# A change to a kernel

A Trainium2 kernel in raw Bass. Each change is traced through the code before it is run; then its result is given, and at the end why.

## The inputs

From the reference program:

~~~python
kernel_name = 'mk_macaron_d1_jaxref_r8_1a7ed7'
~~~

The reference program's inputs, by name, type and shape:

~~~text
L0_attn_hidden_states: float32 [4, 256, 256]
L0_attn_Wqkv: float32 [768, 256]
L0_attn_Wo: float32 [256, 256]
L0_attn_q_norm_w: float32 [256]
L0_attn_k_norm_w: float32 [256]
L0_attn_w0: float32 [4, 64, 64]
L0_attn_w1: float32 [4, 64, 64]
L0_attn_w2: float32 [4, 64, 64]
L0_attn_lr_w: float32 [12, 256]
L0_attn_lr_b: float32 [12]
L0_attn_qk_scale: float32 [256, 2]
L0_attn_qk_offset: float32 [256, 2]
L0_attn_ttt_norm_w: float32 [64]
L0_ffn_topk_idx: int32 [2, 128, 4]
L0_ffn_topk_weight: float32 [2, 128, 4]
L0_ffn_gate_weight: float32 [16, 176, 256]
L0_ffn_up_weight: float32 [16, 176, 256]
L0_ffn_down_weight: float32 [16, 256, 176]
~~~

## The kernel

This version passes the check below. Parts that the changes do not touch are left out, as marked.

~~~python
import math
from contextlib import ExitStack
import concourse.bass as bass
from concourse import mybir
F32 = mybir.dt.float32
BF16 = mybir.dt.bfloat16
I32 = mybir.dt.int32
ALU = mybir.AluOpType
ACT = mybir.ActivationFunctionType
AX = mybir.AxisListType
P = 128
B, S, D = 4, 256, 256
H, HD = 16, 16
NH, FD = 4, 64
E, I, TOPK = 16, 176, 4
DK = D // P
FT = E * I // P
NPAIR = NH // 2
VPAD = 16
NPAR = 6 * D + FD + 3 * NH
MASKED = -1.0e30
BASE_LR_INV = 0.001 + math.log(-math.expm1(-0.001))
ORDER = [(1, 0), (1, 1), (2, 0), (0, 0), (2, 1), (0, 1), (3, 0), (3, 1)]
NT = len(ORDER)
def unit_heads(t, u):
    return [2 * u, 2 * u + 1, 8 + 2 * u, 9 + 2 * u] if t == 0 else [2 * u, 2 * u + 1]
KV_SLOT = {1: 0, 2: 1, 0: 0, 3: 1}
UNITS = [4 if t == 0 else 8 for _, t in ORDER]
UBASE = [sum(UNITS[:n]) for n in range(NT + 1)]
def schedule():
    ffn = [[("G", f), ("G1", f)] + sum(
        ([("F", f, i)] + ([("D", f, i - 1)] if i else []) for i in range(FT)), [])
        + [("D", f, FT - 1), ("FE", f)] for f in range(2)]
    steps = [("L", 0), ("G", 0), ("P1", 0), ("G1", 0), ("P2", 0), ("C",), ("N", 0), ("N2", 0)]
    ffn1, ffn2 = ffn[0][2:], ffn[1]
    steps += ffn1[:8]
    ffn1 = ffn1[8:]
    steps += [("P3", 0), ("P4", 0)]
    for n in range(NT + 1):
        last, here, nxt = n - 1 >= 0, n < NT, n + 1 < NT
        misc = ([("L", n + 1)] if nxt else []) + ([("O0", n - 1), ("O1", n - 1)] if last else []) + ([("P1", n + 1)] if nxt else []) \
            + ([("Ta", n)] if here else []) + ([("O2", n - 1)] if last else []) \
            + ([("P2", n + 1)] if nxt else []) + ([("O3", n - 1)] if last else []) \
            + ([("Tb", n)] if here else []) + ([("N", n + 1)] if nxt else []) \
            + ([("Tc1", n)] if here else []) + ([("N2", n + 1), ("P3", n + 1)] if nxt else []) \
            + ([("Tc2", n)] if here else []) + ([("P4", n + 1)] if nxt else []) \
            + ([("Tc3", n)] if here else [])
        fill = []
        if n < 2:
            k = len(ffn1) // 3 if n == 0 else len(ffn1)
            fill, ffn1 = ffn1[:k], ffn1[k:]
        if n == 6:
            at = misc.index(("O3", n - 1)) + 1
            fill = [None] * 22 + ffn2[:14]
            ffn2 = ffn2[14:]
        if n == 7:
            fill, ffn2 = ffn2[:24], ffn2[24:]
        if n == 8:
            fill, ffn2 = ffn2, []
        units = UNITS[n] if here else 1
        slots = []
        for u in range(units):
            slots.append([])
        out = []
        for u in range(units):
            a = misc[len(misc) * u // units:len(misc) * (u + 1) // units]
            f = [x for x in fill[len(fill) * u // units:len(fill) * (u + 1) // units] if x]
            mix = []
            while a or f:
                if a:
                    mix.append(a.pop(0))
                if f:
                    mix.append(f.pop(0))
                if len(f) > len(a):
                    mix.append(f.pop(0))
            if here:
                half = len(mix) // 2
                out += [("S", n, u)] + mix[:half] + [("T", n, u)] + mix[half:] + [("V", n, u)]
            else:
                out += mix
        steps += out
    return steps
SCHEDULE = schedule()
def build(nc, x_d, wff_d, wqkv_d, wo_d, w02_d, w1_d, idx_d, topw_d, par_d, ident_d, mask_d, small_d, expand_d,
          out_d):
    ctx = ExitStack()
    with ctx:
        def sb(name, shape, dt=F32):
            return ctx.enter_context(nc.sbuf_tensor(name, shape, dt))
        def bank(name, dt=F32, n=512):
            return ctx.enter_context(nc.psum_tensor(name, [P, n], dt))
        def sem(name):
            return ctx.enter_context(nc.semaphore(name))
# ... lines 94 to 100 left out
        identb = sb("identb", [P, P], BF16)
        mask = sb("mask", [P, 3 * P], BF16)
        cosw = sb("cosw", [P, 2, 512])
        sinw = sb("sinw", [P, 2, 512])
        halfc = sb("halfc", [P, 16])
# ... lines 106 to 108 left out
        INIT = 2
        trig = small[:, 0:48].rearrange("p (t k d) -> p t k d", t=2, k=3)
# ... lines 111 to 119 left out
        coef3 = sb("coef3", [P, 2, 3 * E], BF16)
        coefT = sb("coefT", [3 * E, 2 * P], BF16)
        coefx = sb("coefx", [P, FT, 2 * P])
# ... lines 123 to 152 left out
        ss8 = sb("ss8", [P, 2 * NH])
        nrm = sb("nrm", [P, 2 * NH])
# ... lines 155 to 170 left out
        expand = pST[:].rearrange("p a b -> p (a b)").bitcast(BF16)[0:3 * E, 0:FT * P]
# ... lines 172 to 174 left out
        aS = sb("aS", [P, D])
# ... lines 176 to 190 left out
        ttw, yS = tt, tt
        yT = sb("yT", [P, DK, P])
        GU = [bank("GU0"), bank("GU1")]
        DN = bank("DN")
        SC = bank("SC")
        PT = bank("PT")
        OT = bank("OT")
        X = bank("X")
        Y = bank("Y")
        qknw, scl, off = par[:, 0:512], par[:, 512:1024], par[:, 1024:1536]
        ttw_w, lrb = par[:, 1536:1536 + FD], par[:, 1536 + FD:NPAR]
        l_x = [sem(f"l_x{b}") for b in range(B)]
        l_route, l_par, l_small, l_ident, l_mask = (sem(n) for n in ("l_route", "l_par", "l_small", "l_ident", "l_mask"))
# ... lines 204 to 206 left out
        zeroed, consts, masks_ready, trig_ready = sem("zeroed"), sem("consts"), sem("masks_ready"), sem("trig_ready")
        coef_ready, coefT_psum, coefT_ready, coefx_psum, coefx_ready = (
            sem(n) for n in ("coef_ready", "coefT_psum", "coefT_ready", "coefx_psum", "coefx_ready"))
        dve_chain, act_chain, pool_chain = sem("dve_chain"), sem("act_chain"), sem("pool_chain")
        fstats, frstd, fxn_ready, fxT_psum, fxT_ready = (sem(n) for n in ("fstats", "frstd", "fxn_ready", "fxT_psum", "fxT_ready"))
        gu_ready, fth_ready, gated, h_ready, down_done, ffn_added = (
            sem(n) for n in ("gu_ready", "fth_ready", "gated", "h_ready", "down_done", "ffn_added"))
        ln_stats, ln_rstd, xn_ready, xnT_psum, xnT_ready, qkv_ready = (
            sem(n) for n in ("ln_stats", "ln_rstd", "xn_ready", "xnT_psum", "xnT_ready", "qkv_ready"))
        ss_ready, rqk_ready, th_ready, silu_ready, qk_scaled, qkv_sb, ez_ready, rz_ready, lr_ready = (
            sem(n) for n in ("ss_ready", "rqk_ready", "th_ready", "silu_ready", "qk_scaled", "qkv_sb", "ez_ready",
                             "rz_ready", "lr_ready"))
        f_ready, rope_ready, sqf_ready, ss8_ready, nrm_ready, fn_ready = (
            sem(n) for n in ("f_ready", "rope_ready", "sqf_ready", "ss8_ready", "nrm_ready", "fn_ready"))
        fT_psum, qkT_psum, fT_ready, qkT_ready, fvT_psum, fvT_ready = (
            sem(n) for n in ("fT_psum", "qkT_psum", "fT_ready", "qkT_ready", "fvT_psum", "fvT_ready"))
        scores_ready, nmax_ready, exp_done, pT_psum, pT_ready, pv_done = (
            sem(n) for n in ("scores_ready", "nmax_ready", "exp_done", "pT_psum", "pT_ready", "pv_done"))
        oS_ready, o_psum, attn_ready, y_ready, yT_psum, yT_ready, wo_psum, x2_ready = (
            sem(n) for n in ("oS_ready", "o_psum", "attn_ready", "y_ready", "yT_psum", "yT_ready", "wo_psum", "x2_ready"))
        ta_psum, ta_ready, grads_ready, dd_ready, tb_psum, w_updated = (
            sem(n) for n in ("ta_psum", "ta_ready", "grads_ready", "dd_ready", "tb_psum", "w_updated"))
        gq_psum, tq_ready, hq_ready, oi_psum, sqo_ready, ss4_ready, r4_ready, tt_ready, ttw_ready = (
            sem(n) for n in ("gq_psum", "tq_ready", "hq_ready", "oi_psum", "sqo_ready", "ss4_ready", "r4_ready",
                             "tt_ready", "ttw_ready"))
        def heads(ap, n, w):
            return ap.rearrange("p (n w) -> p n w", n=n, w=w)
        def spread(ap, n, w):
            return ap.unsqueeze(2).broadcast_to([P, n, w])
        def w_old(n):
            b, t = ORDER[n]
            return INIT if t == 0 else KV_SLOT[b]
        block = ctx.enter_context(nc.Block())
        @block.sync
        def _(sp):
            sp.dma_start(xs[:, 1], x_d[1].rearrange("(t p) d -> p t d", p=P)).then_inc(l_x[1], 16)
            sp.dma_start(ident[:], ident_d).then_inc(l_ident, 16)
            sp.dma_start(xs[:, 0], x_d[0].rearrange("(t p) d -> p t d", p=P)).then_inc(l_x[0], 16)
            sp.dma_start(wqkv[:], wqkv_d).then_inc(l_wqkv, 16)
            sp.dma_start(par[:], par_d.partition_broadcast(P)).then_inc(l_par, 16)
            sp.dma_start(small[:], small_d).then_inc(l_small, 16)
            sp.dma_start(idx_i[:], idx_d).then_inc(l_route, 16)
            sp.dma_start(topw[:], topw_d).then_inc(l_route, 16)
            sp.dma_start(expand, expand_d.bitcast(BF16)).then_inc(l_expand, 16)
            sp.dma_start(wff[:, 0:2, :], wff_d[:, 0:2, :]).then_inc(l_wff[0], 16)
            sp.dma_start(maskf[:], mask_d).then_inc(l_mask, 16)
            sp.wait_ge(zeroed, 3)
            for h in range(NH):
                p, a = h // 2, h % 2
                rows = slice(FD * a, FD * a + FD)
                sp.dma_start(w02[rows, INIT, p, :, FD * a:FD * a + FD], w02_d[h]).then_inc(l_init, 16)
                sp.dma_start(w1oh[rows, INIT, p, FD * a:FD * a + FD], w1_d[h, 0]).then_inc(l_init, 16)
                sp.dma_start(w1ho[rows, INIT, p, FD * a:FD * a + FD], w1_d[h, 1]).then_inc(l_init, 16)
            for i in range(1, FT // 2):
                sp.dma_start(wff[:, 2 * i:2 * i + 2, :], wff_d[:, 2 * i:2 * i + 2, :]).then_inc(l_wff[i], 16)
                if i == 2:
                    sp.dma_start(wo[:], wo_d).then_inc(l_wo, 16)
                    for b in (2, 3):
                        sp.dma_start(xs[:, b], x_d[b].rearrange("(t p) d -> p t d", p=P)).then_inc(l_x[b], 16)
            for n, (b, t) in enumerate(ORDER):
                if b:
                    sp.wait_ge(x2_ready, n + 1)
                    sp.dma_start(out_d[b, t * P:(t + 1) * P, :], xs[:, b, t]).then_inc(stored, 16)
            sp.wait_ge(ffn_added, 2)
            sp.dma_start(out_d[0].rearrange("(t p) d -> p t d", p=P), xs[:, 0]).then_inc(stored, 16)
            sp.wait_ge(stored, 16 * 7)
        @block.gpsimd
        def _(pool):
            links = [0]
            def link(ins):
                links[0] += 1
                ins.then_inc(pool_chain, 1)
                pool.wait_ge(pool_chain, links[0])
            pool.memset(w02[:], 0.0).then_inc(zeroed, 1)
            pool.memset(w1oh[:], 0.0).then_inc(zeroed, 1)
            pool.memset(w1ho[:], 0.0).then_inc(zeroed, 1)
            pool.memset(vS[:, :, :, D:D + VPAD], 0.0).then_inc(consts, 1)
            link(pool.memset(halfc[:, 0:8], -0.5))
            link(pool.memset(halfc[:, 8:16], 0.5))
            pool.wait_ge(l_par, 16)
            pool.wait_ge(l_small, 16)
            link(pool.tensor_scalar(qknw[:, 0:D], qknw[:, 0:D], HD ** -0.5, None, ALU.mult))
            link(pool.tensor_scalar(scl, scl, 0.5, None, ALU.mult))
            link(pool.tensor_scalar(lrb, lrb, BASE_LR_INV, None, ALU.add))
            nw = qknw.rearrange("p (h k d) -> p h k d", k=2, d=8)
            for t in range(2):
                co = cosw[:, t].rearrange("p (h k d) -> p h k d", k=2, d=8)
                si_ = sinw[:, t].rearrange("p (h k d) -> p h k d", k=2, d=8)
                for k in range(2):
                    def angle(a):
                        return trig[:, t, a].unsqueeze(1).broadcast_to([P, 2 * H, 8])
                    pool.tensor_tensor(co[:, :, k], nw[:, :, k], angle(0), ALU.mult)
                    last = pool.tensor_tensor(si_[:, :, k], nw[:, :, 1 - k], angle(1 + k), ALU.mult)
            last.then_inc(trig_ready, 1)
            for step in SCHEDULE:
                kind, n = step[0], step[1] if len(step) > 1 else 0
                if kind == "L":
                    s = n % 2
                    pool.wait_ge(ln_stats, n + 1)
                    link(pool.tensor_scalar(lve[:, s:s + 1], lmv[:, s, 1:2], 1e-5, None, ALU.add))
                    pool.tensor_tensor(lrs[:, s:s + 1], lve[:, s:s + 1], halfc[:, 0:1], ALU.pow).then_inc(ln_rstd, 1)
                elif kind == "G":
                    pool.wait_ge(fstats, n + 1)
                    link(pool.tensor_scalar(fve[:], fmv[:, :, 1], 1e-5, None, ALU.add))
                    pool.tensor_tensor(frs[:], fve[:], halfc[:, 0:2], ALU.pow).then_inc(frstd, 1)
                elif kind == "F":
                    i = step[2]
                    m = n * FT + i
                    pool.wait_ge(gated, m + 1)
                    if m >= 3:
                        pool.wait_ge(down_done, m - 2)
                    if m == 0:
                        pool.wait_ge(coefx_ready, FT // 2)
                    pool.tensor_tensor(fh[:, m % 3], fb[:, m % 2], coefx[:, i], ALU.mult).then_inc(h_ready, 1)
                elif kind == "P2":
                    s, t = n % 2, ORDER[n][1]
                    pool.wait_ge(ss_ready, n + 1)
                    link(pool.tensor_scalar(msqk[:, s], ssqk[:, s], 1.0 / D, 1e-6, ALU.mult, ALU.add))
                    pool.tensor_tensor(rqk[:, s], msqk[:, s], halfc[:, 0:2], ALU.pow).then_inc(rqk_ready, 1)
                    pool.wait_ge(silu_ready, n + 1)
                    if n >= 1:
                        pool.wait_ge(fn_ready, n)
                        pool.wait_ge(rope_ready, n)
                    link(pool.tensor_tensor(f1[:], s2[:], scl, ALU.mult))
                    pool.tensor_tensor(f2[:], f1[:], off, ALU.add).then_inc(f_ready, 1)
                    pool.wait_ge(qk_scaled, n + 1)
                    pool.wait_ge(f_ready, n + 1)
                    if n == 0:
                        pool.wait_ge(trig_ready, 1)
                    pool.tensor_tensor(rp1[:], qks[:], cosw[:, t], ALU.mult)
                    src = qks[:].rearrange("p (h k d) -> p h k d", k=2, d=8)
                    dst = rp2.rearrange("p (h k d) -> p h k d", k=2, d=8)
                    tab = sinw[:, t].rearrange("p (h k d) -> p h k d", k=2, d=8)
                    pool.tensor_tensor(dst[:, :, 0], src[:, :, 1], tab[:, :, 0], ALU.mult)
                    link(pool.tensor_tensor(dst[:, :, 1], src[:, :, 0], tab[:, :, 1], ALU.mult))
                    pool.tensor_tensor(rope[:], rp1[:], rp2, ALU.add).then_inc(rope_ready, 1)
                elif kind == "N":
                    s = n % 2
                    pool.wait_ge(ss8_ready, n + 1)
                    pool.tensor_tensor(nrm[:], ss8[:], halfc[:, 8:16], ALU.pow).then_inc(nrm_ready, 1)
                    pool.wait_ge(rz_ready, n + 1)
                    link(pool.tensor_tensor(lz[:, 0], ez[:], rz[:], ALU.mult))
                    link(pool.tensor_tensor(lz[:, 1], lz[:, 0], lz[:, 0], ALU.mult))
                    link(pool.tensor_scalar(lz[:, 2], lz[:, 1], 1 / 17, 1 / 15, ALU.mult, ALU.add))
                    for j, c in enumerate([13, 11, 9, 7, 5, 3, 1]):
                        link(pool.tensor_tensor(lz[:, 3 + 2 * j], lz[:, 2 + 2 * j], lz[:, 1], ALU.mult))
# ... lines 353 to 355 left out
                    link(pool.tensor_tensor(lr[:, s], lz[:, 18], z[:, 2], ALU.add))
                    pool.tensor_scalar(lrh[:, s], lr[:, s, NH:2 * NH], 0.5, None, ALU.mult).then_inc(lr_ready, 1)
                elif kind == "Ta":
                    s = n % 2
                    pool.wait_ge(grads_ready, n + 1)
                    pool.wait_ge(lr_ready, n + 1)
                    if n >= 1:
# ... lines 363 to 371 left out
                elif kind == "Tc2":
                    pool.wait_ge(ss4_ready, n + 1)
                    link(pool.tensor_scalar(ms4[:], ss4[:], 1.0 / FD, 1e-6, ALU.mult, ALU.add))
                    pool.tensor_tensor(r4[:], ms4[:], halfc[:, 0:NH], ALU.pow).then_inc(r4_ready, 1)
                elif kind == "Tc3":
                    pool.wait_ge(tt_ready, n + 1)
                    pool.tensor_tensor(heads(ttw[:], NH, FD), heads(tt[:], NH, FD),
                                       ttw_w.unsqueeze(1).broadcast_to([P, NH, FD]), ALU.mult).then_inc(ttw_ready, 1)
                elif kind == "O1":
                    pool.wait_ge(attn_ready, n + 1)
                    pool.wait_ge(ttw_ready, n + 1)
                    pool.tensor_tensor(yS[:], aS[:], ttw[:], ALU.add).then_inc(y_ready, 1)
        @block.scalar
        def _(act):
            links = [0]
            def link(ins):
                links[0] += 1
                ins.then_inc(act_chain, 1)
                act.wait_ge(act_chain, links[0])
            for step in SCHEDULE:
                kind, n = step[0], step[1] if len(step) > 1 else 0
                if kind == "C":
                    for i in range(0, FT // 2, 2):
                        act.wait_ge(coefx_psum, i + 1)
                        act.activation(coefx[:, 2 * i:2 * i + 2], heads(GU[i % 2][:], 2, D), ACT.Copy)\
                           .then_inc(coefx_ready, 1)
                        if i + 1 < FT // 2:
                            act.wait_ge(coefx_psum, i + 2)
                            act.activation(coefx[:, 2 * i + 2:2 * i + 4], heads(GU[1][:], 2, D), ACT.Copy)\
                               .then_inc(coefx_ready, 1)
                elif kind == "G1":
                    act.wait_ge(fxT_psum, n + 1)
                    act.activation(fxT[:], heads(GU[0][:], DK, 2 * P), ACT.Copy).then_inc(fxT_ready, 1)
                elif kind == "F":
                    m = n * FT + step[2]
                    act.wait_ge(gu_ready, m + 1)
                    if m >= 2:
                        act.wait_ge(gated, m - 1)
                    act.activation(fth[:, m % 2], GU[m % 2][:, 0:D], ACT.Tanh, scale=0.5).then_inc(fth_ready, 1)
                elif kind == "P1":
                    act.wait_ge(xnT_psum, n + 1)
                    if n >= 1:
                        act.wait_ge(qkv_ready, n)
                    act.activation(xnT[:], heads(X[:, 0:D], DK, P), ACT.Copy).then_inc(xnT_ready, 1)
                elif kind == "P2":
                    (b, t), s = ORDER[n], n % 2
# ... lines 418 to 477 left out
                elif kind == "O2":
                    act.wait_ge(yT_psum, n + 1)
                    act.activation(yT[:], heads(Y[:, 0:D], DK, P), ACT.Copy).then_inc(yT_ready, 1)
        @block.vector
        def _(dve):
            links = [0]
            def link(ins):
                links[0] += 1
                ins.then_inc(dve_chain, 1)
                dve.wait_ge(dve_chain, links[0])
            dve.wait_ge(l_ident, 16)
            dve.tensor_copy(identb[:], ident[:])
            dve.wait_ge(l_mask, 16)
            dve.tensor_copy(mask[:], maskf[:]).then_inc(masks_ready, 1)
            for step in SCHEDULE:
                kind, n = step[0], step[1] if len(step) > 1 else 0
                if kind == "C":
                    dve.wait_ge(l_route, 32)
                    dve.wait_ge(l_small, 16)
                    link(dve.tensor_copy(idx_f[:], idx_i[:]))
                    for t in range(2):
                        for k in range(TOPK):
                            last = dve.tensor_scalar(coef1[:, t, k], expert_no, idx_f[:, t, k:k + 1],
                                                     topw[:, t, k:k + 1], ALU.is_equal, ALU.mult)
                    link(last)
                    link(dve.tensor_reduce(coef[:], coef1[:].rearrange("p t k e -> p t e k"), AX.X, ALU.add))
                    link(dve.tensor_copy(coef3[:, :, 0:E], coef[:]))
                    link(dve.tensor_tensor(coef_r[:, 0], coef[:], coef3[:, :, 0:E], ALU.subtract))
                    link(dve.tensor_copy(coef3[:, :, E:2 * E], coef_r[:, 0]))
                    link(dve.tensor_tensor(coef_r[:, 1], coef_r[:, 0], coef3[:, :, E:2 * E], ALU.subtract))
                    dve.tensor_copy(coef3[:, :, 2 * E:3 * E], coef_r[:, 1]).then_inc(coef_ready, 1)
                    dve.wait_ge(coefT_psum, 1)
                    dve.tensor_copy(coefT[:], GU[1][:].bitcast(BF16)[0:3 * E, 0:2 * P]).then_inc(coefT_ready, 1)
                elif kind == "L":
                    (b, t), s = ORDER[n], n % 2
                    dve.wait_ge(l_x[b], 16)
                    if b == 0:
                        dve.wait_ge(ffn_added, 1)
                    link(dve.bn_stats(lst[:, s], xs[:, b, t]))
                    dve.bn_aggr(lmv[:, s], lst[:, s]).then_inc(ln_stats, 1)
                elif kind == "G":
                    dve.wait_ge(l_x[0], 16)
                    if n == 1:
                        dve.wait_ge(x2_ready, ORDER.index((0, 1)) + 1)
                    dve.bn_stats(fst[:, 0], xs[:, 0, 0])
                    link(dve.bn_stats(fst[:, 1], xs[:, 0, 1]))
                    dve.bn_aggr(fmv[:, 0], fst[:, 0])
                    dve.bn_aggr(fmv[:, 1], fst[:, 1]).then_inc(fstats, 1)
                elif kind == "G1":
                    dve.wait_ge(frstd, n + 1)
                    for t in range(2):
                        last = dve.tensor_scalar(fxn[:, t], xs[:, 0, t], fmv[:, t, 0:1], frs[:, t:t + 1],
                                                 ALU.subtract, ALU.mult)
                    last.then_inc(fxn_ready, 1)
                elif kind == "F":
                    m = n * FT + step[2]
# ... lines 534 to 541 left out
                elif kind == "FE":
                    dve.wait_ge(down_done, (n + 1) * FT)
                    x0 = xs[:, 0].rearrange("p t d -> p (t d)")
                    dve.tensor_tensor(x0, x0, DN[:], ALU.add).then_inc(ffn_added, 1)
                elif kind == "P1":
                    (b, t), s = ORDER[n], n % 2
                    dve.wait_ge(ln_rstd, n + 1)
                    if n >= 1:
                        dve.wait_ge(xnT_psum, n)
                    dve.tensor_scalar(xn[:], xs[:, b, t], lmv[:, s, 0:1], lrs[:, s:s + 1],
                                      ALU.subtract, ALU.mult).then_inc(xn_ready, 1)
                elif kind == "P2":
                    (b, t), s = ORDER[n], n % 2
                    dve.wait_ge(trig_ready, 1)
                    dve.wait_ge(th_ready, n + 1)
                    if n >= 1:
                        dve.wait_ge(f_ready, n)
                    dve.scalar_tensor_tensor(s2[:], th[:, 0:512], 1.0, qks[:], ALU.add, ALU.mult)
                    dve.scalar_tensor_tensor(s2v[:, s], th[:, 512:768], 1.0, vS[:, KV_SLOT[b], t, 0:D],
                                             ALU.add, ALU.mult)
# ... lines 562 to 570 left out
                elif kind == "N":
                    dve.wait_ge(sqf_ready, n + 1)
                    dve.tensor_reduce(ss8[:], heads(sqf[:], 2 * NH, FD), AX.X, ALU.add).then_inc(ss8_ready, 1)
                    dve.wait_ge(ez_ready, n + 1)
                    link(dve.tensor_scalar(z[:, 3], ez[:], 2.0, None, ALU.add))
# ... lines 576 to 585 left out
                elif kind == "P3":
# ... lines 587 to 589 left out
                    for k in range(2):
                        last = dve.tensor_scalar(qTm[:, s, k], heads(Y[:, 0:D], 2, P), head_mask[:, k:k + 1], None,
                                                 ALU.mult)
                    last.then_inc(qkT_ready, 1)
                elif kind == "S":
                    nh = 4 if ORDER[n][1] == 0 else 2
# ... lines 596 to 599 left out
                elif kind == "T":
                    q = UBASE[n] + step[2]
                    if q % 2 == 0:
                        dve.wait_ge(pT_psum, q + 1)
                        if q >= 2:
                            dve.wait_ge(pv_done, q - 1)
                        dve.tensor_copy(pT[:, q % 2], PT[:]).then_inc(pT_ready, 1)
                elif kind == "O0":
                    dve.wait_ge(pv_done, UBASE[n + 1])
                    if n >= 1:
                        dve.wait_ge(attn_ready, n)
                    dve.reciprocal(rinv[:], rsum[:, n % 2])
                    dve.tensor_copy(oS[:], OT[:]).then_inc(oS_ready, 1)
                elif kind == "O1":
                    dve.wait_ge(o_psum, n + 1)
                    dve.wait_ge(oS_ready, n + 1)
                    if n >= 1:
                        dve.wait_ge(y_ready, n)
                    o = X[:].rearrange("p (h w) -> p h w", w=2 * HD)[:, :, 0:HD]
                    dve.tensor_tensor(heads(aS[:], H, HD), o, spread(rinv[:], H, HD), ALU.mult)\
                       .then_inc(attn_ready, 1)
                elif kind == "O3":
                    b, t = ORDER[n]
                    dve.wait_ge(wo_psum, n + 1)
                    dve.tensor_tensor(xs[:, b, t], xs[:, b, t], X[:, 0:D], ALU.add).then_inc(x2_ready, 1)
                elif kind == "Ta":
                    g = X[:].rearrange("p (h k d) -> p h k d", h=NPAIR, k=2)
                    gate, up, dh = g[:, :, 0], g[:, :, 1], heads(Y[:, 0:D], NPAIR, P)
# ... lines 628 to 637 left out
                    link(dve.tensor_tensor(heads(tg[:], NPAIR, P), heads(q3[:], NPAIR, P), dh, ALU.mult))
                    dve.tensor_tensor(heads(dg[:], NPAIR, P), heads(tg[:], NPAIR, P), up, ALU.mult).then_inc(grads_ready, 1)
                elif kind == "Tb":
                    old, new, t = w_old(n), KV_SLOT[ORDER[n][0]], ORDER[n][1]
# ... lines 642 to 665 left out
                elif kind == "Tc2":
                    dve.wait_ge(sqo_ready, n + 1)
                    dve.tensor_reduce(ss4[:], heads(sqo[:], NH, FD), AX.X, ALU.add).then_inc(ss4_ready, 1)
                elif kind == "Tc3":
                    dve.wait_ge(r4_ready, n + 1)
                    if n >= 1:
                        dve.wait_ge(yT_psum, n)
                    dve.tensor_tensor(heads(tt[:], NH, FD), heads(Y[:, 0:D], NH, FD), spread(r4[:], NH, FD), ALU.mult)\
                       .then_inc(tt_ready, 1)
        @block.tensor
        def _(pe):
            def wait_all(*pairs):
                for s, v in pairs:
                    pe.wait_ge(s, v)
            pe.wait_ge(l_ident, 16)
            for step in SCHEDULE:
                kind, n = step[0], step[1] if len(step) > 1 else 0
                if kind == "C":
                    pe.wait_ge(coef_ready, 1)
                    for t in range(2):
                        mm = pe.transpose(GU[1][:].bitcast(BF16)[0:3 * E, t * P:(t + 1) * P], coef3[:, t], identb[:])
                    mm.then_inc(coefT_psum, 1)
                    pe.wait_ge(coefT_ready, 1)
                    pe.wait_ge(l_expand, 16)
                    pe.wait_ge(fxT_ready, 1)
                    for i in range(FT):
                        j = i // 2
                        if i % 2 == 0 and j >= 2:
                            pe.wait_ge(coefx_ready, j - 1)
                        mm = pe.matmul(GU[j % 2][:, (i % 2) * D:(i % 2 + 1) * D], expand[:, i * P:(i + 1) * P],
                                       coefT[:], start=True, stop=True)
                        if i % 2:
                            mm.then_inc(coefx_psum, 1)
                elif kind == "G1":
                    pe.wait_ge(fxn_ready, n + 1)
                    if n:
                        pe.wait_ge(gated, n * FT)
                    for t in range(2):
                        for k in range(DK):
                            mm = pe.transpose(GU[0][:, k * D + t * P:k * D + (t + 1) * P], fxn[:, t, k * P:(k + 1) * P],
                                              ident[:])
                    mm.then_inc(fxT_psum, 1)
                elif kind == "F":
                    i = step[2]
                    m = n * FT + i
                    if i == 0:
                        pe.wait_ge(fxT_ready, n + 1)
                        if n == 0:
                            pe.wait_ge(coefx_ready, FT // 2)
                    if n == 0:
                        pe.wait_ge(l_wff[i // 2], 16)
                    if m >= 2:
                        pe.wait_ge(gated, m - 1)
                    for g in range(2):
                        for k in range(DK):
# ... lines 721 to 734 left out
                elif kind == "P1":
                    pe.wait_ge(xn_ready, n + 1)
                    if n >= 2:
                        pe.wait_ge(attn_ready, n - 1)
                    elif n == 1:
                        pe.wait_ge(fvT_ready, 1)
                    for k in range(DK):
                        mm = pe.transpose(X[:, k * P:(k + 1) * P], xn[:, k * P:(k + 1) * P], ident[:])
                    mm.then_inc(xnT_psum, 1)
                elif kind == "P2":
                    s = n % 2
                    pe.wait_ge(xnT_ready, n + 1)
                    if n == 0:
                        pe.wait_ge(l_wqkv, 16)
                    else:
                        pe.wait_ge(grads_ready, n)
                    if n >= 2:
                        pe.wait_ge(yT_ready, n - 1)
                    for k in range(DK):
                        pe.matmul(X[:], xnT[:, k], wqkv[:, k, 0:512], start=(k == 0), stop=(k == DK - 1))
                    for k in range(DK):
                        mm = pe.matmul(Y[:, 0:D + 3 * NH], xnT[:, k], wqkv[:, k, 512:], start=(k == 0),
                                       stop=(k == DK - 1))
                    mm.then_inc(qkv_ready, 1)
                elif kind == "P3":
                    s = n % 2
                    pe.wait_ge(fn_ready, n + 1)
                    if n == 0:
                        pe.wait_ge(qkv_sb, 1)
                    else:
                        wait_all((hq_ready, n), (w_updated, n))
# ... lines 766 to 778 left out
                elif kind == "S":
# ... lines 780 to 782 left out
                    w = 512 // nh
                    if u == 0:
                        pe.wait_ge(qkT_ready, n + 1)
                        pe.wait_ge(masks_ready, 1)
                    if q:
                        pe.wait_ge(exp_done, q)
                    added = mask[:, t * P:t * P + w].unsqueeze(1).broadcast_to([P, nh, w])
                    pe.matmul(SC[:], identb[:], added, start=True, stop=False, skip_group_check=True)
                    for a, h in enumerate(unit_heads(t, u)):
                        c, j, par_ = h // 8, (h % 8) // 2, h % 2
                        rows = slice(32 * j, 32 * j + 32)
                        mm = pe.matmul(SC[:, a * w:(a + 1) * w], qTm[rows, s, par_, c], kT[rows, KV_SLOT[b], c, 0:w],
                                       start=False, stop=(a == nh - 1), skip_group_check=True)
# ... lines 796 to 804 left out
                elif kind == "V":
# ... lines 806 to 808 left out
                    if u == 0:
                        pe.wait_ge(qkv_sb, n + 1)
                        pe.wait_ge(consts, 1)
                        if n:
# ... lines 813 to 829 left out
                elif kind == "O2":
                    pe.wait_ge(y_ready, n + 1)
                    if n + 1 < NT:
                        pe.wait_ge(grads_ready, n + 2)
                    else:
                        pe.wait_ge(tt_ready, n + 1)
                    for k in range(DK):
                        mm = pe.transpose(Y[:, k * P:(k + 1) * P], yS[:, k * P:(k + 1) * P], ident[:])
                    mm.then_inc(yT_psum, 1)
                elif kind == "O3":
                    pe.wait_ge(yT_ready, n + 1)
                    if n + 2 < NT:
                        pe.wait_ge(qkv_sb, n + 3)
                    elif n + 1 < NT:
                        pe.wait_ge(grads_ready, n + 2)
                    else:
                        pe.wait_ge(attn_ready, n + 1)
                    if n == 0:
                        pe.wait_ge(l_wo, 16)
                    for k in range(DK):
                        mm = pe.matmul(X[:, 0:D], yT[:, k], wo[:, k], start=(k == 0), stop=(k == DK - 1))
                    mm.then_inc(wo_psum, 1)
                elif kind == "Ta":
                    s, old = n % 2, w_old(n)
                    wait_all((fT_ready, n + 1), (fvT_ready, n + 1))
                    if old == INIT:
                        wait_all((l_init, 16 * 3 * NH), (zeroed, 3))
                    else:
                        pe.wait_ge(w_updated, ORDER.index((ORDER[n][0], 0)) + 1)
                    if n + 1 < NT:
                        pe.wait_ge(xnT_ready, n + 2)
                    else:
                        pe.wait_ge(attn_ready, n)
                    if n:
                        pe.wait_ge(tt_ready, n)
                    else:
                        pe.wait_ge(qkT_ready, 1)
                    for p in range(NPAIR):
                        pe.matmul(X[:, p * D:(p + 1) * D], fT[:, 2 + p], w02[:, old, p], start=True, stop=True)
                    for p in range(NPAIR):
                        mm = pe.matmul(Y[:, p * P:(p + 1) * P], fvT[:, p], w1oh[:, old, p], start=True, stop=True)
                    mm.then_inc(ta_psum, 1)
                elif kind == "Tb":
                    s, t = n % 2, ORDER[n][1]
                    pe.wait_ge(dd_ready, n + 1)
                    if n:
                        pe.wait_ge(x2_ready, n)
                    if n + 1 < NT:
                        pe.wait_ge(qkv_sb, n + 2)
                    else:
                        pe.wait_ge(yT_ready, n)
                    for p in range(NPAIR):
                        cols = slice(p * P, (p + 1) * P)
                        kcols = slice(D + p * P, D + (p + 1) * P)
                        pe.matmul(X[:, p * D:(p + 1) * D], fn[:, kcols], dd[:, p], start=True, stop=True)
                        mm = pe.matmul(Y[:, cols], hid[:, cols], vl[:, cols], start=True, stop=True)
# ... lines 886 to 896 left out
                elif kind == "Tc2":
                    pe.wait_ge(hq_ready, n + 1)
                    if n + 1 < NT:
                        pe.wait_ge(qkT_ready, n + 2)
                    for p in range(NPAIR):
                        mm = pe.matmul(Y[:, p * P:(p + 1) * P], hqT[:, p], w1ho[:, KV_SLOT[ORDER[n][0]], p], start=True, stop=True)
                    mm.then_inc(oi_psum, 1)
def kernel(**inputs):
# ... lines 905 to 907 left out
    def get(name):
        return np.asarray(inputs[name])
# ... lines 910 to 928 left out
    trig = np.stack([cos, -sin, sin], axis=1).reshape(2, P, 3, 8).transpose(1, 0, 2, 3).reshape(P, 48)
    part = np.arange(P)
    parity = (part // HD) % 2
    small = np.concatenate([trig, np.stack([parity == 0, parity == 1], 1), np.tile(np.arange(E), (P, 1))], axis=1)
    qi, kj = part[:, None], part[None, :]
    causal = np.where(kj <= qi, 0.0, MASKED)
    before = np.where(kj > qi, 0.0, MASKED)
    mask = np.concatenate([causal, before, causal], axis=1)
    quarter = np.uint16(0x3E80)
    expand = np.tile(quarter * (np.arange(E)[:, None] == (np.arange(E * I) // I)[None, :]), (3, 1)).astype(np.uint16)
# ... lines 939 to 945 left out
    aps = [nc.dram_tensor(k + "_dram", v.shape, mybir.dt.from_np(v.dtype), kind="ExternalInput").ap() for k, v in arrays.items()]
    aps.append(nc.dram_tensor("out", (B, S, D), F32, kind="ExternalOutput").ap())
# ... lines 948 to 951 left out
~~~

## The check

Each version is built for the chip and then run in the instruction-level simulator with its race detector on. The run must end, and the outputs must be finite and agree with the reference within bounds. A version can fail by a data race, a semaphore race, a deadlock, NaN or inf, wrong values, a read of memory that it has not written, or a refusal by the build. The simulator fills memory that was never written with NaN and refuses most reads of bytes that still belong to an earlier tile.

## Change 1, to the kernel above

~~~diff
--- before.py
+++ after.py
@@ -27,58 +27,42 @@
 KV_SLOT = {1: 0, 2: 1, 0: 0, 3: 1}
 UNITS = [4 if t == 0 else 8 for _, t in ORDER]
 UBASE = [sum(UNITS[:n]) for n in range(NT + 1)]
+STEPS = [
+    (0.00, "L", 1), (0.02, "O0", -1), (0.08, "O1", -1), (0.10, "P1", 1), (0.20, "P2", 1), (0.28, "Ta", 0),
+    (0.36, "O2", -1), (0.40, "N", 1), (0.48, "O3", -1), (0.56, "N2", 1), (0.60, "Tb", 0), (0.70, "Tc1", 0),
+    (0.80, "P3", 1), (0.84, "Tc2", 0), (0.88, "P4", 1), (0.95, "Tc3", 0)]
+AT_TS, AT_V = 0.0, 0.5
+LAG = 2
+FILL = [(0, 0, 11, 0.0), (0, 1, 99, 0.0), (1, 6, 16, 0.6), (1, 7, 22, 0.0), (1, 8, 99, 0.0)]
 def schedule():
-    ffn = [[("G", f), ("G1", f)] + sum(
-        ([("F", f, i)] + ([("D", f, i - 1)] if i else []) for i in range(FT)), [])
-        + [("D", f, FT - 1), ("FE", f)] for f in range(2)]
-    steps = [("L", 0), ("G", 0), ("P1", 0), ("G1", 0), ("P2", 0), ("C",), ("N", 0), ("N2", 0)]
-    ffn1, ffn2 = ffn[0][2:], ffn[1]
-    steps += ffn1[:8]
-    ffn1 = ffn1[8:]
-    steps += [("P3", 0), ("P4", 0)]
+    ffn = []
+    for f in range(2):
+        steps = []
+        for i in range(FT + LAG):
+            steps += ([("F", f, i)] if i < FT else []) + ([("D", f, i - LAG)] if i >= LAG else [])
+        ffn.append(steps + [("FE", f)])
+    ffn[1] = [("G", 1), ("G1", 1)] + ffn[1]
+    steps = [("L", 0), ("G", 0), ("P1", 0), ("G1", 0), ("R",), ("P2", 0), ("C",), ("N", 0)] + ffn[0][:4]
+    steps += [("N2", 0)] + ffn[0][4:10] + [("P3", 0), ("P4", 0), ("S", 0, 0)]
+    ffn[0] = ffn[0][10:]
     for n in range(NT + 1):
-        last, here, nxt = n - 1 >= 0, n < NT, n + 1 < NT
-        misc = ([("L", n + 1)] if nxt else []) + ([("O0", n - 1), ("O1", n - 1)] if last else []) + ([("P1", n + 1)] if nxt else []) \
-            + ([("Ta", n)] if here else []) + ([("O2", n - 1)] if last else []) \
-            + ([("P2", n + 1)] if nxt else []) + ([("O3", n - 1)] if last else []) \
-            + ([("Tb", n)] if here else []) + ([("N", n + 1)] if nxt else []) \
-            + ([("Tc1", n)] if here else []) + ([("N2", n + 1), ("P3", n + 1)] if nxt else []) \
-            + ([("Tc2", n)] if here else []) + ([("P4", n + 1)] if nxt else []) \
-            + ([("Tc3", n)] if here else [])
-        fill = []
-        if n < 2:
-            k = len(ffn1) // 3 if n == 0 else len(ffn1)
-            fill, ffn1 = ffn1[:k], ffn1[k:]
-        if n == 6:
-            at = misc.index(("O3", n - 1)) + 1
-            fill = [None] * 22 + ffn2[:14]
-            ffn2 = ffn2[14:]
-        if n == 7:
-            fill, ffn2 = ffn2[:24], ffn2[24:]
-        if n == 8:
-            fill, ffn2 = ffn2, []
-        units = UNITS[n] if here else 1
-        slots = []
-        for u in range(units):
-            slots.append([])
-        out = []
-        for u in range(units):
-            a = misc[len(misc) * u // units:len(misc) * (u + 1) // units]
-            f = [x for x in fill[len(fill) * u // units:len(fill) * (u + 1) // units] if x]
-            mix = []
-            while a or f:
-                if a:
-                    mix.append(a.pop(0))
-                if f:
-                    mix.append(f.pop(0))
-                if len(f) > len(a):
-                    mix.append(f.pop(0))
-            if here:
-                half = len(mix) // 2
-                out += [("S", n, u)] + mix[:half] + [("T", n, u)] + mix[half:] + [("V", n, u)]
-            else:
-                out += mix
-        steps += out
+        slot = [(at, (kind, n + d)) for at, kind, d in STEPS if 0 <= n + d < NT]
+        for u in range(UNITS[n] if n < NT else 0):
+            ts = [("T", n, u)]
+            if u + 1 < UNITS[n]:
+                ts.append(("S", n, u + 1))
+            elif n + 1 < NT:
+                ts.append(None)
+            slot += [((u + AT_TS) / UNITS[n], x) for x in ts if x]
+            slot.append(((u + AT_V) / UNITS[n], ("V", n, u)))
+        for f, m, count, start in FILL:
+            if m == n:
+                part, ffn[f] = ffn[f][:count], ffn[f][count:]
+                slot += [(start + (1 - start) * (i + 0.5) / len(part), x) for i, x in enumerate(part)]
+        steps += [x for _, x in sorted(slot, key=lambda y: y[0])]
+        if n + 1 < NT:
+            steps.append(("S", n + 1, 0))
+    assert not ffn[0] and not ffn[1]
     return steps
 SCHEDULE = schedule()
 def build(nc, x_d, wff_d, wqkv_d, wo_d, w02_d, w1_d, idx_d, topw_d, par_d, ident_d, mask_d, small_d, expand_d,
@@ -283,21 +267,6 @@
             pool.memset(vS[:, :, :, D:D + VPAD], 0.0).then_inc(consts, 1)
             link(pool.memset(halfc[:, 0:8], -0.5))
             link(pool.memset(halfc[:, 8:16], 0.5))
-            pool.wait_ge(l_par, 16)
-            pool.wait_ge(l_small, 16)
-            link(pool.tensor_scalar(qknw[:, 0:D], qknw[:, 0:D], HD ** -0.5, None, ALU.mult))
-            link(pool.tensor_scalar(scl, scl, 0.5, None, ALU.mult))
-            link(pool.tensor_scalar(lrb, lrb, BASE_LR_INV, None, ALU.add))
-            nw = qknw.rearrange("p (h k d) -> p h k d", k=2, d=8)
-            for t in range(2):
-                co = cosw[:, t].rearrange("p (h k d) -> p h k d", k=2, d=8)
-                si_ = sinw[:, t].rearrange("p (h k d) -> p h k d", k=2, d=8)
-                for k in range(2):
-                    def angle(a):
-                        return trig[:, t, a].unsqueeze(1).broadcast_to([P, 2 * H, 8])
-                    pool.tensor_tensor(co[:, :, k], nw[:, :, k], angle(0), ALU.mult)
-                    last = pool.tensor_tensor(si_[:, :, k], nw[:, :, 1 - k], angle(1 + k), ALU.mult)
-            last.then_inc(trig_ready, 1)
             for step in SCHEDULE:
                 kind, n = step[0], step[1] if len(step) > 1 else 0
                 if kind == "L":
@@ -319,7 +288,7 @@
                         pool.wait_ge(coefx_ready, FT // 2)
                     pool.tensor_tensor(fh[:, m % 3], fb[:, m % 2], coefx[:, i], ALU.mult).then_inc(h_ready, 1)
                 elif kind == "P2":
-                    s, t = n % 2, ORDER[n][1]
+                    s = n % 2
                     pool.wait_ge(ss_ready, n + 1)
                     link(pool.tensor_scalar(msqk[:, s], ssqk[:, s], 1.0 / D, 1e-6, ALU.mult, ALU.add))
                     pool.tensor_tensor(rqk[:, s], msqk[:, s], halfc[:, 0:2], ALU.pow).then_inc(rqk_ready, 1)
@@ -329,6 +298,10 @@
                         pool.wait_ge(rope_ready, n)
                     link(pool.tensor_tensor(f1[:], s2[:], scl, ALU.mult))
                     pool.tensor_tensor(f2[:], f1[:], off, ALU.add).then_inc(f_ready, 1)
+                elif kind == "N":
+                    s, t = n % 2, ORDER[n][1]
+                    pool.wait_ge(ss8_ready, n + 1)
+                    pool.tensor_tensor(nrm[:], ss8[:], halfc[:, 8:16], ALU.pow).then_inc(nrm_ready, 1)
                     pool.wait_ge(qk_scaled, n + 1)
                     pool.wait_ge(f_ready, n + 1)
                     if n == 0:
@@ -340,10 +313,6 @@
                     pool.tensor_tensor(dst[:, :, 0], src[:, :, 1], tab[:, :, 0], ALU.mult)
                     link(pool.tensor_tensor(dst[:, :, 1], src[:, :, 0], tab[:, :, 1], ALU.mult))
                     pool.tensor_tensor(rope[:], rp1[:], rp2, ALU.add).then_inc(rope_ready, 1)
-                elif kind == "N":
-                    s = n % 2
-                    pool.wait_ge(ss8_ready, n + 1)
-                    pool.tensor_tensor(nrm[:], ss8[:], halfc[:, 8:16], ALU.pow).then_inc(nrm_ready, 1)
                     pool.wait_ge(rz_ready, n + 1)
                     link(pool.tensor_tensor(lz[:, 0], ez[:], rz[:], ALU.mult))
                     link(pool.tensor_tensor(lz[:, 1], lz[:, 0], lz[:, 0], ALU.mult))
@@ -377,10 +346,6 @@
                     pool.wait_ge(tt_ready, n + 1)
                     pool.tensor_tensor(heads(ttw[:], NH, FD), heads(tt[:], NH, FD),
                                        ttw_w.unsqueeze(1).broadcast_to([P, NH, FD]), ALU.mult).then_inc(ttw_ready, 1)
-                elif kind == "O1":
-                    pool.wait_ge(attn_ready, n + 1)
-                    pool.wait_ge(ttw_ready, n + 1)
-                    pool.tensor_tensor(yS[:], aS[:], ttw[:], ALU.add).then_inc(y_ready, 1)
         @block.scalar
         def _(act):
             links = [0]
@@ -393,11 +358,11 @@
                 if kind == "C":
                     for i in range(0, FT // 2, 2):
                         act.wait_ge(coefx_psum, i + 1)
-                        act.activation(coefx[:, 2 * i:2 * i + 2], heads(GU[i % 2][:], 2, D), ACT.Copy)\
+                        act.activation(coefx[:, 2 * i:2 * i + 2], heads(SC[:], 2, D), ACT.Copy)\
                            .then_inc(coefx_ready, 1)
                         if i + 1 < FT // 2:
                             act.wait_ge(coefx_psum, i + 2)
-                            act.activation(coefx[:, 2 * i + 2:2 * i + 4], heads(GU[1][:], 2, D), ACT.Copy)\
+                            act.activation(coefx[:, 2 * i + 2:2 * i + 4], heads(PT[:], 2, D), ACT.Copy)\
                                .then_inc(coefx_ready, 1)
                 elif kind == "G1":
                     act.wait_ge(fxT_psum, n + 1)
@@ -507,7 +472,23 @@
                     link(dve.tensor_tensor(coef_r[:, 1], coef_r[:, 0], coef3[:, :, E:2 * E], ALU.subtract))
                     dve.tensor_copy(coef3[:, :, 2 * E:3 * E], coef_r[:, 1]).then_inc(coef_ready, 1)
                     dve.wait_ge(coefT_psum, 1)
-                    dve.tensor_copy(coefT[:], GU[1][:].bitcast(BF16)[0:3 * E, 0:2 * P]).then_inc(coefT_ready, 1)
+                    dve.tensor_copy(coefT[:], OT[:].bitcast(BF16)[0:3 * E, 0:2 * P]).then_inc(coefT_ready, 1)
+                elif kind == "R":
+                    dve.wait_ge(l_par, 16)
+                    dve.wait_ge(l_small, 16)
+                    link(dve.tensor_scalar(qknw[:, 0:D], qknw[:, 0:D], HD ** -0.5, None, ALU.mult))
+                    link(dve.tensor_scalar(scl, scl, 0.5, None, ALU.mult))
+                    link(dve.tensor_scalar(lrb, lrb, BASE_LR_INV, None, ALU.add))
+                    nw = qknw.rearrange("p (h k d) -> p h k d", k=2, d=8)
+                    for t in range(2):
+                        co = cosw[:, t].rearrange("p (h k d) -> p h k d", k=2, d=8)
+                        si_ = sinw[:, t].rearrange("p (h k d) -> p h k d", k=2, d=8)
+                        for k in range(2):
+                            def angle(a):
+                                return trig[:, t, a].unsqueeze(1).broadcast_to([P, 2 * H, 8])
+                            dve.tensor_tensor(co[:, :, k], nw[:, :, k], angle(0), ALU.mult)
+                            last = dve.tensor_tensor(si_[:, :, k], nw[:, :, 1 - k], angle(1 + k), ALU.mult)
+                    last.then_inc(trig_ready, 1)
                 elif kind == "L":
                     (b, t), s = ORDER[n], n % 2
                     dve.wait_ge(l_x[b], 16)
@@ -552,7 +533,6 @@
                                       ALU.subtract, ALU.mult).then_inc(xn_ready, 1)
                 elif kind == "P2":
                     (b, t), s = ORDER[n], n % 2
-                    dve.wait_ge(trig_ready, 1)
                     dve.wait_ge(th_ready, n + 1)
                     if n >= 1:
                         dve.wait_ge(f_ready, n)
@@ -613,11 +593,12 @@
                 elif kind == "O1":
                     dve.wait_ge(o_psum, n + 1)
                     dve.wait_ge(oS_ready, n + 1)
-                    if n >= 1:
-                        dve.wait_ge(y_ready, n)
+                    dve.wait_ge(ttw_ready, n + 1)
                     o = X[:].rearrange("p (h w) -> p h w", w=2 * HD)[:, :, 0:HD]
                     dve.tensor_tensor(heads(aS[:], H, HD), o, spread(rinv[:], H, HD), ALU.mult)\
                        .then_inc(attn_ready, 1)
+                    dve.wait_ge(attn_ready, n + 1)
+                    dve.tensor_tensor(yS[:], aS[:], ttw[:], ALU.add).then_inc(y_ready, 1)
                 elif kind == "O3":
                     b, t = ORDER[n]
                     dve.wait_ge(wo_psum, n + 1)
@@ -683,16 +664,15 @@
                 if kind == "C":
                     pe.wait_ge(coef_ready, 1)
                     for t in range(2):
-                        mm = pe.transpose(GU[1][:].bitcast(BF16)[0:3 * E, t * P:(t + 1) * P], coef3[:, t], identb[:])
+                        mm = pe.transpose(OT[:].bitcast(BF16)[0:3 * E, t * P:(t + 1) * P], coef3[:, t], identb[:])
                     mm.then_inc(coefT_psum, 1)
                     pe.wait_ge(coefT_ready, 1)
                     pe.wait_ge(l_expand, 16)
-                    pe.wait_ge(fxT_ready, 1)
                     for i in range(FT):
                         j = i // 2
                         if i % 2 == 0 and j >= 2:
                             pe.wait_ge(coefx_ready, j - 1)
-                        mm = pe.matmul(GU[j % 2][:, (i % 2) * D:(i % 2 + 1) * D], expand[:, i * P:(i + 1) * P],
+                        mm = pe.matmul((SC, PT)[j % 2][:, (i % 2) * D:(i % 2 + 1) * D], expand[:, i * P:(i + 1) * P],
                                        coefT[:], start=True, stop=True)
                         if i % 2:
                             mm.then_inc(coefx_psum, 1)
@@ -710,8 +690,6 @@
                     m = n * FT + i
                     if i == 0:
                         pe.wait_ge(fxT_ready, n + 1)
-                        if n == 0:
-                            pe.wait_ge(coefx_ready, FT // 2)
                     if n == 0:
                         pe.wait_ge(l_wff[i // 2], 16)
                     if m >= 2:
@@ -746,10 +724,10 @@
                     pe.wait_ge(xnT_ready, n + 1)
                     if n == 0:
                         pe.wait_ge(l_wqkv, 16)
-                    else:
-                        pe.wait_ge(grads_ready, n)
                     if n >= 2:
-                        pe.wait_ge(yT_ready, n - 1)
+                        pe.wait_ge(tt_ready, n - 1)
+                    elif n == 1:
+                        pe.wait_ge(qkT_ready, 1)
                     for k in range(DK):
                         pe.matmul(X[:], xnT[:, k], wqkv[:, k, 0:512], start=(k == 0), stop=(k == DK - 1))
                     for k in range(DK):
@@ -786,6 +764,8 @@
                         pe.wait_ge(masks_ready, 1)
                     if q:
                         pe.wait_ge(exp_done, q)
+                    else:
+                        pe.wait_ge(coefx_ready, FT // 2)
                     added = mask[:, t * P:t * P + w].unsqueeze(1).broadcast_to([P, nh, w])
                     pe.matmul(SC[:], identb[:], added, start=True, stop=False, skip_group_check=True)
                     for a, h in enumerate(unit_heads(t, u)):
@@ -838,9 +818,7 @@
                     mm.then_inc(yT_psum, 1)
                 elif kind == "O3":
                     pe.wait_ge(yT_ready, n + 1)
-                    if n + 2 < NT:
-                        pe.wait_ge(qkv_sb, n + 3)
-                    elif n + 1 < NT:
+                    if n + 1 < NT:
                         pe.wait_ge(grads_ready, n + 2)
                     else:
                         pe.wait_ge(attn_ready, n + 1)
@@ -857,13 +835,10 @@
                     else:
                         pe.wait_ge(w_updated, ORDER.index((ORDER[n][0], 0)) + 1)
                     if n + 1 < NT:
-                        pe.wait_ge(xnT_ready, n + 2)
+                        pe.wait_ge(qkv_sb, n + 2)
                     else:
                         pe.wait_ge(attn_ready, n)
-                    if n:
                         pe.wait_ge(tt_ready, n)
-                    else:
-                        pe.wait_ge(qkT_ready, 1)
                     for p in range(NPAIR):
                         pe.matmul(X[:, p * D:(p + 1) * D], fT[:, 2 + p], w02[:, old, p], start=True, stop=True)
                     for p in range(NPAIR):
@@ -874,9 +849,6 @@
                     pe.wait_ge(dd_ready, n + 1)
                     if n:
                         pe.wait_ge(x2_ready, n)
-                    if n + 1 < NT:
-                        pe.wait_ge(qkv_sb, n + 2)
-                    else:
                         pe.wait_ge(yT_ready, n)
                     for p in range(NPAIR):
                         cols = slice(p * P, (p + 1) * P)
~~~

### Trace

1. Hunks in order.
   - Schedule: `STEPS`, `FILL`, `LAG = 2`. S(n,u+1) precedes V(n,u), P2(n+1) precedes Ta(n), and N/N2(n+1) precede Tb(n).
   - Pool: the table preparation (`qknw`, `scl`, `lrb`, `cosw`, `sinw`) leaves. Rope moves from P2 to N. O1's add leaves.
   - ACT C: reads SC/PT instead of GU.
   - DVE: coefT comes from OT, `R` is added, the `trig_ready` wait leaves P2, and O1 gains the yS add and a `ttw_ready` wait.
   - PE: coefT goes to OT and expansion to SC/PT. The `fxT_ready` wait leaves C and a `coefx_ready` wait leaves F. Waits are altered in P2, S(q=0), O3, Ta and Tb.

2. Schedule counts. FT = 16*176/128 = 22. Each ffn list has 22 F + 22 D + FE = 45 steps. For f=0, 10 go in the prologue, 11 in slot 0 and 24 in slot 1, leaving none. For f=1, 47 = 16 + 22 + 9. Both conditions of the assert hold. `UNITS[n]` is not read at n = 8. `sorted` uses only the key and is stable, so L(n+1) then T(n,0), S(n,1) hold at 0.0.

3. Does LAG 2 deadlock with three `fh` slots? Pool F(m) waits `down_done, m - 2`, which means D(m-3). PE order is F(m), D(m-2), so D(m-3) stands earlier. For m=3, D0 is the fourth ffn step and F3 the fifth. For m=21, D18 precedes F21. In the second pass, m=22 needs 20 of the 22 D steps of pass one. `PE F` waits `gated, m - 1`, supplied by DVE F(m-2). There is no cycle.

4. FE(0) falls in slot 1 and L(3), which waits `ffn_added, 1`, in slot 2. G(1) waits `x2_ready, 6`, which is O3(5), in slot 6 at 0.48. The fill starts at 0.6125, so it is later on every queue. G1(1) needs `gated, 22`, already reached.

5. Banks in C. The coefT transposes write OT and DVE copies it, then PE waits `coefT_ready, 1`. V(0,0) writes OT only after that wait. Expansion j even goes to SC and odd to PT. ACT reads SC for even i and PT for i+1. The waits `coefx_ready, j - 1` free the bank used by j-2. ACT increments 6 + 5 = 11 times, and S with q = 0 waits `coefx_ready, 11`, which frees SC and PT before scores and before T(0,0). `expand` sits in `pST`. ACT can write that only after scores, which PE produces after its C matmuls.

6. GU. F(0,0) waits `fxT_ready, 1`, so ACT has finished GU[0]. Nothing in C touches GU now. Pool still waits for all of `coefx` at m = 0.

7. R on DVE. It waits `l_par` and `l_small`. The three in-place updates are each linked before the tables are computed. `trig_ready` goes up on the last of the in-order DVE operations, and pool N(0) waits for it before reading `cosw`. Pool P2 reads `scl` and `off` after `silu_ready`, a DVE signal later than the linked scaling and the `l_par` wait. `ttw_w` is reached later through `tt_ready`. The broadcast operands are ordinary SBUF views and legal on VectorE. No other printed engine branch has an `R`, and none is needed.

8. Rope in N. Pool P2(n) waits `rope_ready, n`, the previous tile's, so it cannot block on its own N. In N, `ss8_ready` comes from DVE N, fed by `sqf_ready` and therefore by `f_ready` of pool P2. `nrm_ready` is issued before rope, so DVE N2 is not held by it. The ACT guard that protects `qks` is left out.

9. S, T, V order within a tile: T(q), S(q+1), V(q). PE S(q+1) waits `exp_done, q + 1`, from ACT S(q), earlier. DVE T(q) waits `pv_done, q - 1`, which is V(q-2). O0(n-1) at 0.02 frees OT, and V(n,0) stands at 0.0625 or 0.125, later. No cycle shows. ACT's depth guards on `pST` are left out.

10. X and Y through slot n.
    - P1(n+1) waits `attn_ready, n`, so O1(n-1) has read X.
    - P2(n+1) waits `xnT_ready` for X. For Y it waits `tt_ready, n`, Tc3(n-1)'s read, or at n+1 = 1 `qkT_ready, 1`.
    - Ta(n) waits `qkv_sb, n + 2`. Does that cover the Y reads of the lr columns? The old Tb(0) wrote Y with only `qkv_sb, 2` and a `dd_ready` older than P2(1), so a Y read outside `qkv_sb` would have been unguarded there.
    - O2(n-1) waits `grads_ready, n + 1`, and Ta(n) at 0.28 precedes 0.36. O3(n-1) waits the same value for X.
    - Tb(n) waits `x2_ready, n` and `yT_ready, n`. For n = 0, `dd_ready` follows pool's `grads_ready` wait.
    - At n = 7, Ta waits `attn_ready, 7` and `tt_ready, 7`; O3(7) waits `attn_ready, 8`.
    
    Every bank handover has a completion wait, which meets the PSUM collision rule of the Trainium skill's PSUM page.

11. O1 on DVE. `ttw` and `yS` are both `tt`. Pool's product is awaited by `ttw_ready, n + 1`. The `aS` product is followed by a wait on `attn_ready, n + 1`, closing the same-engine read-after-write that the VectorE page warns of. The add is elementwise in place. The next `tt` write, Tc3, waits `yT_psum, n`. `y_ready` has one incrementer.

12. `fn` under the new order. PE Tb(n) reads `fn[:, kcols]`, with no slot index. N2(n+1), at 0.56, now precedes Tb(n), at 0.60. Does the next `fn` overwrite it? The writer's lines are left out (lines 576-585). If it waits `tb_psum, n`, does that hang? PE Tb(n) needs `dd_ready` (pool Ta, 0.28), `x2_ready, n` (DVE O3, 0.48) and `yT_ready, n` (ACT O2, 0.36), all queued before N2 on their engines. PE has no N2 branch, so a guarded write would simply pause. Placing N2 after O3 fits that arrangement. Without a guard it would be a race. The printed lines show no fault.

13. ACT P2(n+1) ahead of Ta(n). A hidden wait on `grads_ready` there would hang. Those lines are left out. The printed P2 code shows no such need on pool or DVE: their waits there name the previous tile's `f_ready`, `fn_ready` and `rope_ready`, all issued in the previous slot.

14. Weighing. The printed code gives a consistent order, exact counts and replaced waits at each moved bank. The riskiest new access is the earlier P2(n+1) write of X and Y before Ta(n), closed by `pe.wait_ge(tt_ready, n - 1)` and then `pe.wait_ge(qkv_sb, n + 2)`. The leftover risk is the unseen guard of `fn`, which would show as a data race. The forecast is a pass.

Verdict before the run: it passes the check (chance of passing: 70 in 100).

### Result

The version passed the check.

## Why change 1 passed

A near version deadlocked:

~~~text
DeadlockException: Deadlock detected!
simulate(): machine quiescent with 24 timeline(s) still parked — deadlock:
  core 0 I-127: parked on SemWait { wait: SyncWait { sync_type: semaphore, id: 157, ant_name: Some("silu_ready"), wait_mode: sem_ge_imm, wait_value: Some(1), wait_reg: None }, receive_overhead_ns: 35 }
  core 0 I-1622: parked on SemWait { wait: SyncWait { sync_type: semaphore, id: 128, ant_name: Some("trig_ready"), wait_mode: sem_ge_imm, wait_value: Some(1), wait_reg: None }, receive_overhead_ns: 11 }
[cut]
~~~

From that version to this one:

~~~diff
--- before.py
+++ after.py
@@ -43,5 +43,5 @@
         ffn.append(steps + [("FE", f)])
     ffn[1] = [("G", 1), ("G1", 1)] + ffn[1]
-    steps = [("L", 0), ("G", 0), ("P1", 0), ("G1", 0), ("P2", 0), ("C",), ("N", 0)] + ffn[0][:4]
+    steps = [("L", 0), ("G", 0), ("P1", 0), ("G1", 0), ("R",), ("P2", 0), ("C",), ("N", 0)] + ffn[0][:4]
     steps += [("N2", 0)] + ffn[0][4:10] + [("P3", 0), ("P4", 0), ("S", 0, 0)]
     ffn[0] = ffn[0][10:]
@@ -458,19 +458,4 @@
                 kind, n = step[0], step[1] if len(step) > 1 else 0
                 if kind == "C":
-                    dve.wait_ge(l_par, 16)
-                    dve.wait_ge(l_small, 16)
-                    link(dve.tensor_scalar(qknw[:, 0:D], qknw[:, 0:D], HD ** -0.5, None, ALU.mult))
-                    link(dve.tensor_scalar(scl, scl, 0.5, None, ALU.mult))
-                    link(dve.tensor_scalar(lrb, lrb, BASE_LR_INV, None, ALU.add))
-                    nw = qknw.rearrange("p (h k d) -> p h k d", k=2, d=8)
-                    for t in range(2):
-                        co = cosw[:, t].rearrange("p (h k d) -> p h k d", k=2, d=8)
-                        si_ = sinw[:, t].rearrange("p (h k d) -> p h k d", k=2, d=8)
-                        for k in range(2):
-                            def angle(a):
-                                return trig[:, t, a].unsqueeze(1).broadcast_to([P, 2 * H, 8])
-                            dve.tensor_tensor(co[:, :, k], nw[:, :, k], angle(0), ALU.mult)
-                            last = dve.tensor_tensor(si_[:, :, k], nw[:, :, 1 - k], angle(1 + k), ALU.mult)
-                    last.then_inc(trig_ready, 1)
                     dve.wait_ge(l_route, 32)
                     dve.wait_ge(l_small, 16)
@@ -489,4 +474,20 @@
                     dve.wait_ge(coefT_psum, 1)
                     dve.tensor_copy(coefT[:], OT[:].bitcast(BF16)[0:3 * E, 0:2 * P]).then_inc(coefT_ready, 1)
+                elif kind == "R":
+                    dve.wait_ge(l_par, 16)
+                    dve.wait_ge(l_small, 16)
+                    link(dve.tensor_scalar(qknw[:, 0:D], qknw[:, 0:D], HD ** -0.5, None, ALU.mult))
+                    link(dve.tensor_scalar(scl, scl, 0.5, None, ALU.mult))
+                    link(dve.tensor_scalar(lrb, lrb, BASE_LR_INV, None, ALU.add))
+                    nw = qknw.rearrange("p (h k d) -> p h k d", k=2, d=8)
+                    for t in range(2):
+                        co = cosw[:, t].rearrange("p (h k d) -> p h k d", k=2, d=8)
+                        si_ = sinw[:, t].rearrange("p (h k d) -> p h k d", k=2, d=8)
+                        for k in range(2):
+                            def angle(a):
+                                return trig[:, t, a].unsqueeze(1).broadcast_to([P, 2 * H, 8])
+                            dve.tensor_tensor(co[:, :, k], nw[:, :, k], angle(0), ALU.mult)
+                            last = dve.tensor_tensor(si_[:, :, k], nw[:, :, 1 - k], angle(1 + k), ALU.mult)
+                    last.then_inc(trig_ready, 1)
                 elif kind == "L":
                     (b, t), s = ORDER[n], n % 2
@@ -533,5 +534,4 @@
                 elif kind == "P2":
                     (b, t), s = ORDER[n], n % 2
-                    dve.wait_ge(trig_ready, 1)
                     dve.wait_ge(th_ready, n + 1)
                     if n >= 1:
~~~

The delicate spot is the one-time table preparation, now on VectorE. DVE P2(0) must not depend on work queued behind it. Pool P2(0), released by `silu_ready`, reads `scl` and must find it already halved.

The passing schedule places `("R",)` before `("P2", 0)`. The `l_par` wait and the linked in-place scaling of `scl` therefore finish before DVE P2. The `cosw` and `sinw` writes end in `last.then_inc(trig_ready, 1)`, and only pool N(0) waits for that.

The near version kept this block in DVE `C`, after `("P2", 0)`, while DVE P2 still began with `dve.wait_ge(trig_ready, 1)`. The only printed increment of `trig_ready` stood behind that wait on the same queue. In the message, I-1622 parked on `trig_ready` at 1 is likely this DVE wait. I-127 parked on `silu_ready` at 1 is likely Pool P2(0), starved by it. The message names no engines.

The rule comes from the code: an in-order stream cannot pass a wait whose only increment comes later in that stream. Dropping the wait but leaving the block in `C` would leave nothing printed that orders the `scl` scaling before Pool's read (not run). The move to `R` covers both.

On a chip. No chip run of this version is shown, and a pass in the simulator leaves that open.

The trace in hindsight. The forecast was right. Step 7 decided it: linked scalings in `R`, then `trig_ready`, then pool N. It never states that the same block in `C`, with DVE P2 still waiting on `trig_ready`, would make DVE wait on itself; step 14 ranks the X and Y writes as riskiest instead.

Step 13, "all issued in the previous slot", fails for P2(1): it is in slot 0, and N(0), which raises `rope_ready` to 1, is in the prologue. Its list of waits is also incomplete: pool P2 waits on `ss_ready` and `silu_ready` at `n + 1`, and DVE P2 on `th_ready` at `n + 1`, all for the current tile.

Step 10, "Every bank handover has a completion wait", exceeds the print, since guards in P3, Tc1 and V are left out. Steps 5 (`pST` writer), 7 (source of `silu_ready`), 8, 9, 12 and 13 also rest partly on left-out lines. The pass settles the `fn` doubt and the ACT P2 doubt for the simulator only.

To carry over. When one-time setup moves to another engine's queue, find each wait on its semaphore and each reader of its buffers. On the new engine the block must stand before any such wait and before the signal that releases those readers.
